# A change to a kernel

A Trainium2 kernel in raw Bass. Each change is traced through the code before it is run; then its result is given, and at the end why.

## The inputs

From the reference program:

~~~python
kernel_name = 'mk_macaron_d2_jaxref_r8_3f34ee'
~~~

The reference program's inputs, by name, type and shape:

~~~text
L0_attn_X: float32 [8, 256, 128]
L0_attn_Wq: float32 [128, 1024]
L0_attn_Wk: float32 [128, 256]
L0_attn_Wv: float32 [128, 256]
L0_attn_Wo: float32 [1024, 128]
L0_ffn_Wg: float32 [128, 8]
L0_ffn_bg: float32 [8]
L0_ffn_W0: float32 [8, 128, 512]
L0_ffn_b0: float32 [8, 512]
L0_ffn_W1: float32 [8, 128, 512]
L0_ffn_b1: float32 [8, 512]
L0_ffn_W2: float32 [8, 512, 128]
L0_ffn_b2: float32 [8, 128]
L1_attn_w: float32 [128]
L1_attn_u: float32 [128]
L1_attn_rk: float32 [128]
L1_attn_rv: float32 [128]
L1_attn_rr: float32 [128]
L1_attn_crk: float32 [128]
L1_attn_crr: float32 [128]
L1_attn_Wk: float32 [128, 128]
L1_attn_Wv: float32 [128, 128]
L1_attn_Wr: float32 [128, 128]
L1_attn_Wck: float32 [512, 128]
L1_attn_Wcv: float32 [128, 512]
L1_attn_Wcr: float32 [128, 128]
L1_attn_ln1_g: float32 [128]
L1_attn_ln1_b: float32 [128]
L1_attn_ln2_g: float32 [128]
L1_attn_ln2_b: float32 [128]
L1_ffn_W1: float32 [8, 128, 512]
L1_ffn_b1: float32 [8, 512]
L1_ffn_W2: float32 [8, 512, 128]
L1_ffn_b2: float32 [8, 128]
L1_ffn_gate_W: float32 [128, 8]
L1_ffn_shared_W: float32 [128, 128]
L1_ffn_shared_b: float32 [128]
L1_ffn_gamma: float32 [128]
L1_ffn_beta: float32 [128]
~~~

## The kernel

This version passes the check below. Parts that the changes do not touch are left out, as marked.

~~~python
import concourse.bass as bass
from concourse import mybir
from contextlib import ExitStack
F32 = mybir.dt.float32
R32 = mybir.dt.float32r
U32 = mybir.dt.uint32
I32 = mybir.dt.int32
ALU = mybir.AluOpType
ACT = mybir.ActivationFunctionType
AX = mybir.AxisListType
P = 128
B, T, D = 8, 256, 128
NT = B * T // P
NBLK = 4
TPB = NT // NBLK
BC = TPB * P
E = 8
HC = 4
EPS = 1e-5
TS = P
# ... lines 21 to 28 stand in the diff
HD, KVH = 64, 4
QW, SINK, WK = 29, 4, 60
QB = -(-T // QW)
KEYS = SINK + WK
ROWS = 4 * QW
LEFT = WK - QW
XAW = LEFT + QB * QW
QPAD = QB * QW
PADS = 8
HIDDEN = -(2.0 ** 126)
ATTN_COLS = 1024 + 256 + 256 + 1024
QCOL, KCOL, VCOL, OCOL = 0, 1024, 1280, 1536
MASKED = -3.0e38
TINY = 1.1754943508222875e-38
KW, VW, RW, CKW, CRW, CVW, RWKV_COLS = 0, 128, 256, 384, 896, 1024, 1536
C_W, C_U, C_RK, C_RV, C_RR, C_CRK, C_CRR, C_G1, C_B1, C_G2, C_B2, N_COLS = range(12)
NEG_INF = -1e38
class Moe:
    def __init__(self, name, gated):
        self.name, self.gated = name, gated
        self.ups = 2 if gated else 1
        self.cols = GLU_COLS if gated else MLP_COLS
        self.places = WSLOTS if gated else PLACES
        self.wcols = (self.ups + 1) * 512
        self.bias_lin = self.wcols
        self.bias_act = self.wcols + HC * (self.ups - 1)
        self.bias_out = self.bias_act + HC
        self.combine_scale = 0.5 if gated else 1.0
        self.func = ACT.Silu if gated else ACT.Gelu
def turns_of(slots, i):
    return len(range(i, NTILE, slots))
def signals_of_one_use(kind, what):
    if kind in ("glu", "mlp"):
        per = {"_up": HC * NTILE, "_act": HC * NTILE, "_hid": HC * NTILE, "_dn": HC * NTILE, "_gT": NTILE, "_xt": NTILE,
               "_ysb": NTILE, "_yT": NTILE, "_yo": NTILE, "_xn_out": 16 * NBLK, "_logits": 1, "_scattered": 16 * NTILE, "_incl": 1, "_offs": 1,
               "_te": 1, "_pos": 1, "_onehot": PIECES, "_table": 1, "_idx": 1, "_gap": 1, "_tanh": 1}
        places = WSLOTS if kind == "glu" else PLACES
        for i in range(places):
            per[f"_w_in{i}"] = 16 * turns_of(places, i)
        for i in range(XSLOTS):
            per[f"_xg_in{i}"] = 16 * turns_of(XSLOTS, i)
# ... lines 70 to 73 left out
OF_ONE_KIND = ("_act", "_shared", "_shared_act", "_out_var", "_out_rstd") + tuple(f"_w_in{i}" for i in range(PLACES)) + tuple(
# ... lines 75 to 77 left out
        self.kind, self.use, self.moe_use = kind, use, moe_use
# ... lines 79 to 82 left out
    def at(self, what, value):
        return value + (self.moe_use if self.shared(what) else self.use) * signals_of_one_use(self.kind, what)
def later(value):
    return not isinstance(value, int) or value > 0
def build_program(nc, x_in, glu_pack, glu_gate, glu_gate_b, mlp_pack, mlp_gate, mlp_shared, mlp_rows,
                  attn_pack, rwkv_pack, rwkv_cols, out, stages=("glu", "attn", "glu", "mlp", "rwkv", "mlp")):
    ctx = ExitStack()
    with ctx:
# ... lines 91 to 93 left out
        def sem(name):
            if name not in sems:
                sems[name] = ctx.enter_context(nc.semaphore(name))
            return sems[name]
        x_tok = sb("x_tok", [P, NT, D])
        ident = sb("ident", [P, P])
        one = sb("one", [P, 1])
        neghalf = sb("neghalf", [P, TPB])
        stats = sb("stats", [P, 3, TPB, 6])
        meanvar = sb("meanvar", [P, 3, TPB, 2])
        var_eps = sb("var_eps", [P, 3, TPB])
        rstd = sb("rstd", [P, 3, TPB])
        scale_in = sb("scale_in", [P, NBLK, TPB])
        shift_in = sb("shift_in", [P, NBLK, TPB])
        var2 = sb("var2", [P, 2, 2, TPB])
        rstd2 = sb("rstd2", [P, 2, 2, TPB])
        mix_cols = sb("mix_cols", [P, N_COLS])
        one_minus = sb("one_minus", [P, 5])
        half_u = sb("half_u", [P, 1])
        xn_tok = sb("xn_tok", [P, 2, TPB, D])
        xn_dram = nc.dram_tensor("xn_rows", [NT * P, D], F32)
        v_rows = nc.dram_tensor("v_rows", [2 * NBLK * 2 * XAW, 256], F32)
        y_dram = nc.dram_tensor("y_rows", [NTILE * TS, D], F32)
        banks = [ctx.enter_context(nc.psum_tensor(f"bank{i}", [P, 512], F32)) for i in range(8)]
# ... lines 118 to 124 stand in the diff
        def turned_out(j):
            return TURNS[2 * (j + OUT) % 3]
        OFFS, TOTS, TABLE = banks[4][:, 0:E], banks[4][:, E:2 * E], banks[4][:, 64:64 + NA]
        tri = sb("tri", [P, P])
        ones_sq = sb("ones_sq", [P, P])
        w8 = sb("w8", [P, E])
        not_first = sb("not_first", [P, E, NT])
        iota128 = sb("iota128", [P, P])
        tile_rows = sb("tile_rows", [P, NA])
        tile_at = sb("tile_at", [P, NTILE])
        code = sb("code", [P, 2 * NT])
        gate_raw = {"glu": sb("glu_gate_raw", [P, E]), "mlp": sb("mlp_gate_raw", [P, E])}
        gate_bias = sb("gate_bias", [P, E])
        shared_raw = sb("shared_raw", [P, D + 1])
        shared_row = sb("shared_row", [1, TPB * D])
        half_gamma = sb("half_gamma", [P, D])
        half_beta = sb("half_beta", [P, D])
        logits = sb("logits", [P, E, NT])
        top = sb("top", [P, 2, NT])
        first8 = sb("first8", [P, 2, NT])
        pick = sb("pick", [P, E, NT])
# ... lines 146 to 160 left out
        sidx = sb("sidx", [P, NA], U32)
        gidx = sb("gidx", [P, NA], U32)
        gap = sb("gap", [P, NT])
        tanh_gap = sb("tanh_gap", [P, NT])
        w_tok = sb("w_tok", [P, 2, NT])
        mask = sb("mask", [P, 3, KEYS], R32)
        ident_r = sb("ident_r", [P, P], R32)
        wo_raw = sb("wo_raw", [P, ATTN_COLS - OCOL])
        ah = sb("attn_hi", [P, OCOL], R32)
        al = sb("attn_lo", [P, OCOL], R32)
        row_at = sb("row_at", [P, 2])
        key_at = sb("key_at", [P, KEYS])
        seen = sb("seen", [P, 3, KEYS])
        def shared_place(*tensors):
            with ExitStack() as place:
                return [place.enter_context(nc.sbuf_tensor(n, s, d)) for n, s, d in tensors]
# ... lines 177 to 183 stand in the diff
        xa_h, xa_l, kd, vd, q_sb, k_sb, v_sb, y_sb, scores, probs, probsT, rowmax, rowsum, rowinv, wo_T = shared_place(
            ("xa_hi", [P, BC], R32), ("xa_lo", [P, BC], R32),
            ("kd", [P, 2, 2, XAW], F32), ("vd", [P, 2, TPB, 2, 2, HD], F32),
            ("q_sb", [P, 2, 2 * QB, 2, 4, QW], F32), ("k_sb", [P, 2, 2 * QB, 2, 2, KEYS], F32),
            ("v_sb", [P, 2, 2, QB, 2, P], F32), ("y_sb", [P, 2, 8, QPAD], F32),
            ("scores", [P, 2, 8, KEYS], F32), ("probs", [P, 4, 8, KEYS], F32), ("probsT", [P, 2, 4 * ROWS], F32),
            ("rowmax", [P, 2, 8], F32), ("rowsum", [P, 2, 8], F32), ("rowinv", [P, 4, 8], F32), ("wo_T", [P, BC], F32))
        zero_rows = y_in[:, 1, 0:2, :].rearrange("p t d -> p (t d)")
        attn_raw = y_in[:, 0, :, :].rearrange("p t d -> p (t d)")[:, 0:OCOL]
        rwkv_in = y_in[:, 0, :, :].rearrange("p t d -> p (t d)")[:, 0:RWKV_COLS]
        def overlapped(x):
            first = x[:, :, 0:WK]
            return bass.AP(first.tensor, first.offset, [list(first.ap[0]), list(first.ap[1]), [QW, QB], [1, WK]])
        (xa, xb_f, xin, kf, vf, rf, mm, t1, t2, ss, aa, qf, zf, relu, kc, sig, outs) = shared_place(
            ("xa", [P, 2, 2, T + 1], F32), ("xb", [P, 2, 2, T + 1], F32), ("xin", [P, NT, D], F32),
            ("kf", [P, B, T], F32), ("vf", [P, B, T], F32), ("rf", [P, B, T], F32), ("mm", [P, B, T + 1], F32),
# ... lines 200 to 218 left out
        def rstd_pool(pool, st, name, n, slot=0):
            pool.wait_ge(sem(st + name + "_var"), st.at(name + "_var", n + 1))
            pool.tensor_tensor(rstd[:, slot, :], var_eps[:, slot, :], neghalf[:, :], ALU.pow).then_inc(
# ... lines 222 to 226 left out
        def moments(v, st, name, src, slot=0):
            for t in range(TPB):
                ins = nc.vector.bn_stats(stats[:, slot, t, :], src(t))
            link(ins)
            for t in range(TPB):
                ins = nc.vector.bn_aggr(meanvar[:, slot, t, :], stats[:, slot, t, :])
            link(ins)
            nc.vector.tensor_scalar_add(var_eps[:, slot, :], meanvar[:, slot, :, 1], EPS).then_inc(
                sem(st + name + "_var"), 1)
        def normalise(v, st, name, src, n, slot=0, dst=None):
            v.wait_ge(sem(st + name + "_rstd"), st.at(name + "_rstd", n + 1))
            dst = dst or (lambda t: xn_tok[:, slot, t, :])
            for t in range(TPB):
                ins = nc.vector.tensor_scalar(dst(t), src(t), meanvar[:, slot, t, 0:1], rstd[:, slot, t:t + 1],
                                              ALU.subtract, ALU.mult)
            return ins
        def layernorm(v, st, name, src, n, dst=None):
# ... lines 244 to 246 left out
        def weight(m, j, first, count):
            at = (j % m.places) * m.cols + first
            return wt_flat[:, at:at + count]
        def tile_weights(sp, n, st, m, j):
            slot = j % m.places
            pack = glu_pack if m.gated else mlp_pack
# ... lines 253 to 255 left out
            sp.dma_start(weight(m, j, 0, m.cols), pack[:, bass.ds(e * m.cols, m.cols)]).then_inc(
                sem(st + f"_w_in{slot}"), 16)
        def zero_values(sp):
            sp.wait_ge(sem("zero_rows_set"), 1)
            runs = 2 * NBLK * 2
            for first, count in ((0, LEFT), (LEFT + T, XAW - LEFT - T)):
                sp.dma_start(bass.AP(v_rows, first * 256, [[XAW * 256, runs], [256, count], [1, 256]]),
                             zero_rows[0:runs, :].unsqueeze(1).broadcast_to([runs, count, 256])).then_inc(
                    sem("v_zero"), 16)
        def store(sp, n, st, m, j):
            sp.wait_ge(sem(st + "_yo"), st.at("_yo", j + 1))
            sp.dma_start(y_dram.ap()[TS * j:TS * (j + 1), :], yo[:, j, :]).then_inc(sem(st + "_scattered"), 16)
        def moe_sp(sp, n, st, m):
# ... lines 269 to 274 left out
            if n == 0:
                for t in range(TPB):
                    sp.dma_start(shared_row[0:1, t * D:(t + 1) * D], mlp_shared[:, D:D + 1].rearrange("d o -> o d"),
# ... lines 278 to 280 left out
            if not m.gated:
# ... lines 282 to 299 left out
        def gather(pool, n, st, m, j):
            slot = j % XSLOTS
            if j >= XSLOTS:
                pool.wait_ge(sem(st + "_gT"), st.at("_gT", j - XSLOTS + 1))
            pool.indirect_dma_start(
                out=xg[:, slot, :], out_offset=None, in_=xn_dram.ap()[:, :],
                in_offset=bass.IndirectOffsetOnAxis(ap=gidx[:, j:j + 1], axis=0)).then_inc(
                sem(st + f"_xg_in{slot}"), 16)
# ... lines 308 to 313 left out
        def scatter(pool, n, st, m, j):
            pool.wait_ge(sem(st + "_yo"), st.at("_yo", j + 1))
            pool.indirect_dma_start(
                out=y_dram.ap()[0:2 * NT * P, :], out_offset=bass.IndirectOffsetOnAxis(ap=sidx[:, j:j + 1], axis=0),
                in_=yo[:, j, :], in_offset=None, bounds_check=SLOTS_BASE - 1, oob_is_err=False).then_inc(
# ... lines 319 to 329 left out
        def moe_pool(pool, n, st, m):
# ... lines 331 to 336 left out
            for j in range(XSLOTS):
                gather(pool, n, st, m, j)
            for j in range(NTILE):
                if j + XSLOTS < NTILE:
                    gather(pool, n, st, m, j + XSLOTS)
                if m.gated and j >= BEHIND:
                    scatter(pool, n, st, m, j - BEHIND)
            if m.gated:
# ... lines 345 to 358 left out
        def moe_act(act, n, st, m):
            def enter(b):
                act.wait_ge(sem(st + "_xT"), st.at("_xT", b + 1))
                act.activation(xT_sb[:, b, :], TRS[b % 2][:, :], ACT.Copy).then_inc(sem(st + "_xT_sb"), 1)
            def norm(b):
                act.wait_ge(sem(st + "_in_shift"), st.at("_in_shift", b + 1))
                for t in range(TPB):
                    ins = act.activation(xm_tok[:, TPB * b + t, :], x_tok[:, TPB * b + t, :], ACT.Identity,
                                         bias=shift_in[:, b, t:t + 1], scale=scale_in[:, b, t:t + 1])
                ins.then_inc(sem(st + "_in_norm"), 1)
            norm(0)
            for b in range(NBLK):
                if b + 1 < NBLK:
                    norm(b + 1)
                enter(b)
            act.wait_ge(sem(st + "_gap"), st.at("_gap", 1))
            act.activation(tanh_gap[:, :], gap[:, :], ACT.Tanh, scale=0.5).then_inc(sem(st + "_tanh"), 1)
            if not m.gated:
                for b in range(NBLK):
                    act.wait_ge(sem(st + "_shared"), st.at("_shared", b + 1))
                    act.activation(sh_tok[:, TPB * b:TPB * (b + 1), :],
                                   banks[b][:, :].rearrange("p (t d) -> p t d", d=D), ACT.Gelu).then_inc(
                        sem(st + "_shared_act"), 1)
            (gated_tiles_act if m.gated else plain_tiles_act)(act, n, st, m)
# ... lines 383 to 414 stand in the diff
                act.wait_ge(sem(st + "_gT"), st.at("_gT", j + 1))
                if j >= 4:
                    act.wait_ge(sem(st + "_up"), st.at("_up", HC * (j - 3)))
                act.activation(xt[:, j % 4, :], turned_in(j), ACT.Copy).then_inc(sem(st + "_xt"), 1)
            def chunk(j, c):
                k = HC * j + c
                act.wait_ge(sem(st + "_up"), st.at("_up", HC * (j + 1)))
                if k >= HIDS:
                    act.wait_ge(sem(st + "_dn"), st.at("_dn", k - HIDS + 1))
                act.activation(hid[:, k % HIDS, :], banks[j % 3][:, c * TS:(c + 1) * TS], m.func,
                               bias=weight(m, j, m.bias_act + c, 1)).then_inc(sem(st + "_hid"), 1)
            def tile_out(j):
                act.wait_ge(sem(st + "_dn"), st.at("_dn", HC * (j + 1)))
                if j >= 3:
                    act.wait_ge(sem(st + "_yT"), st.at("_yT", j - 2))
                act.activation(yt[:, j % 3, :], YD[j % 2], ACT.Identity,
                               bias=weight(m, j, m.bias_out, 1)).then_inc(sem(st + "_ysb"), 1)
            tile_in(0)
            tile_in(1)
            for j in range(NTILE):
                if j + 2 < NTILE:
                    tile_in(j + 2)
                for c in range(HC):
                    chunk(j, c)
                if j:
                    tile_out(j - 1)
            tile_out(NTILE - 1)
        def moe_pe(pe, n, st, m):
            g = "glu" if m.gated else "mlp"
            def enter(b):
# ... lines 445 to 447 left out
                for t in range(TPB):
                    ins = nc.tensor.transpose(TRS[b % 2][:, t * P:(t + 1) * P], xm_tok[:, TPB * b + t, :], ident[:, :])
# ... lines 450 to 463 left out
            def warm(times):
                for _ in range(times):
                    nc.tensor.matmul(banks[4][:, 0:P], ident[:, :], ident[:, :], start=True, stop=True)
# ... lines 467 to 474 left out
            def shared(b):
                nc.tensor.matmul(banks[b][:, :], ones_sq[0:1, :], shared_row[0:1, :], start=True, stop=False)
                for t in range(TPB):
                    ins = nc.tensor.matmul(banks[b][:, t * P:(t + 1) * P], xT_sb[:, b, t * P:(t + 1) * P],
                                           shared_raw[:, 0:D], start=False, stop=t == TPB - 1)
                ins.then_inc(sem(st + "_shared"), 1)
            if not m.gated:
# ... lines 482 to 484 left out
            nc.tensor.matmul(TOTS, ones_sq[:, :], incl[:, :, NT - 1], start=True, stop=True).then_inc(
                sem(st + "_offs"), 1)
            if not m.gated:
                shared(1)
                shared(2)
            for i in range(PIECES):
                pe.wait_ge(sem(st + "_onehot"), st.at("_onehot", i + 1))
                for q in range(2 * NT // PIECES):
                    u = 2 * NT // PIECES * i + q
                    ins = nc.tensor.matmul(TABLE, oh_b[:, u, :], oh_a[:, u, :], start=u == 0, stop=u == 2 * NT - 1)
            ins.then_inc(sem(st + "_table"), 1)
            if not m.gated:
                shared(3)
            (gated_tiles_pe if m.gated else plain_tiles_pe)(pe, n, st, m)
        def gated_tiles_pe(pe, n, st, m):
# ... lines 500 to 545 stand in the diff
                slot = j % XSLOTS
                pe.wait_ge(sem(st + f"_xg_in{slot}"), st.at(f"_xg_in{slot}", 16 * (j // XSLOTS + 1)))
                if j == 2:
                    pe.wait_ge(sem(st + "_shared_act"), st.at("_shared_act", NBLK))
                if j - 3 >= OUT:
                    pe.wait_ge(sem(st + "_yo"), st.at("_yo", j - 2 - OUT))
                elif j >= 3:
                    pe.wait_ge(sem(st + "_xt"), st.at("_xt", j - 2))
                nc.tensor.transpose(turned_in(j), xg[:, slot, :], ident[:, :]).then_inc(sem(st + "_gT"), 1)
            def up(j, c):
                slot = j % m.places
                if c == 0:
                    pe.wait_ge(sem(st + "_xt"), st.at("_xt", j + 1))
                    pe.wait_ge(sem(st + f"_w_in{slot}"), st.at(f"_w_in{slot}", 16 * (j // m.places + 1)))
                    if j >= 3:
                        pe.wait_ge(sem(st + "_hid"), st.at("_hid", HC * (j - 2)))
                    else:
                        pe.wait_ge(sem(st + "_shared_act"), st.at("_shared_act", j + 1))
                nc.tensor.matmul(banks[j % 3][:, c * TS:(c + 1) * TS], weight(m, j, c * P, P), xt[:, j % 4, :],
                                 start=True, stop=True).then_inc(sem(st + "_up"), 1)
            def down(k):
                j, c = k // HC, k % HC
                pe.wait_ge(sem(st + "_hid"), st.at("_hid", k + 1))
                if c == 0 and j >= 2:
                    pe.wait_ge(sem(st + "_ysb"), st.at("_ysb", j - 1))
                nc.tensor.matmul(YD[j % 2], weight(m, j, 512 + c * P, P), hid[:, k % HIDS, :],
                                 start=c == 0, stop=c == HC - 1).then_inc(sem(st + "_dn"), 1)
            def tile_out(j):
                pe.wait_ge(sem(st + "_ysb"), st.at("_ysb", j + 1))
                if j + OUT >= NTILE:
                    pe.wait_ge(sem(st + "_yo"), st.at("_yo", j - 2))
                nc.tensor.transpose(turned_out(j), yt[:, j % 3, :], ident[:, :]).then_inc(sem(st + "_yT"), 1)
            tile_in(0)
            tile_in(1)
            for j in range(NTILE):
                for c in range(HC):
                    up(j, c)
                    k = HC * j + c - PLAG
                    if k >= 0:
                        down(k)
                    if c == 0 and j >= OUT:
                        tile_out(j - OUT)
                    if c == 2 and j + 2 < NTILE:
                        tile_in(j + 2)
            tile_out(NTILE - 4)
            for k in range(HC * NTILE - PLAG, HC * (NTILE - 1)):
                down(k)
            tile_out(NTILE - 3)
            for k in range(HC * (NTILE - 1), HC * NTILE):
                down(k)
            tile_out(NTILE - 2)
            tile_out(NTILE - 1)
        def masks(v):
            v.wait_ge(sem("tables_set"), 8)
            v.wait_ge(sem("ident_set"), 1)
            nc.vector.tensor_copy(ident_r[:, :], ident[:, :])
            for r in range(1, 4):
                link(nc.vector.tensor_scalar(row_at[:, 1:2], row_at[:, 0:1], float(QW), float(-QW),
                                             ALU.is_ge, ALU.mult))
                link(nc.vector.tensor_tensor(row_at[:, 0:1], row_at[:, 0:1], row_at[:, 1:2], ALU.add))
# ... lines 606 to 608 left out
            link(nc.vector.tensor_tensor(seen[:, 2, :], seen[:, 0, :], seen[:, 1, :], ALU.mult))
            for q in range(2):
                link(nc.vector.tensor_scalar(seen[:, q, :], key_at[:, :], float(SINK + LEFT - QW * q), None, ALU.is_ge))
                link(nc.vector.tensor_tensor(seen[:, q, :], seen[:, q, :], seen[:, 2, :], ALU.mult))
# ... lines 613 to 615 left out
            nc.vector.tensor_scalar(mask[:, :, :], seen[:, :, :], -1.0, -HIDDEN, ALU.add, ALU.mult).then_inc(
                sem("mask_ready"), 1)
        def constants(v):
            v.wait_ge(sem("small_in"), 16 * 9)
            nc.vector.tensor_scalar(one_minus[:, :], mix_cols[:, C_RK:C_RK + 5], -1.0, 1.0, ALU.mult, ALU.add)
# ... lines 621 to 624 left out
        def moe_dve(v, n, st, m):
# ... lines 626 to 630 left out
            def enter_norm(b):
                v.wait_ge(sem(st + "_in_rstd"), st.at("_in_rstd", b + 1))
                nc.vector.scalar_tensor_tensor(shift_in[:, b, :], meanvar[:, b % 2, :, 0], -1.0, scale_in[:, b, :],
                                               ALU.mult, ALU.mult).then_inc(sem(st + "_in_shift"), 1)
# ... lines 635 to 647 left out
            if m.gated:
                link(nc.vector.tensor_tensor(logits[:, :, :], lg, gate_bias[:, :].unsqueeze(2).broadcast_to(wide),
                                             ALU.add))
            else:
                link(nc.vector.tensor_copy(logits[:, :, :], lg))
            for k in range(2):
# ... lines 654 to 658 left out
                link(nc.vector.tensor_tensor(pick[:, :, :], pick[:, :, :], weights8, ALU.mult))
                link(nc.vector.tensor_reduce(first8[:, k, :], pick[:, :, :].rearrange(flip), AX.X, ALU.max))
                link(nc.vector.tensor_tensor(chosen[:, k, :, :], weights8, by_token(first8[:, k, :]), ALU.is_equal))
                if k == 0:
                    link(nc.vector.scalar_tensor_tensor(logits[:, :, :], chosen[:, 0, :, :], MASKED, logits[:, :, :],
                                                        ALU.mult, ALU.add))
            link(nc.vector.tensor_tensor(pick[:, :, :], chosen[:, 0, :, :], chosen[:, 1, :, :], ALU.add))
            ins = nc.vector.tensor_tensor_scan(incl[:, :, :].rearrange("p e t -> p (e t)"),
                                               not_first[:, :, :].rearrange("p e t -> p (e t)"),
                                               pick[:, :, :].rearrange("p e t -> p (e t)"), 0.0, ALU.mult, ALU.add)
# ... lines 669 to 672 left out
            link(nc.vector.tensor_scalar_add(over[:, :], TOTS, TS - 1.0))
            link(nc.vector.tensor_scalar(over[:, :], over[:, :], -TS, None, ALU.bitwise_and))
            link(nc.vector.tensor_tensor_scan(upto[:, :], ones_sq[:, 0:E], over[:, :], 0.0, ALU.mult, ALU.add))
# ... lines 676 to 679 left out
            link(nc.vector.tensor_tensor(room[:, :], OFFS, room[:, :], ALU.add))
            nc.vector.tensor_reduce(te_f[0:1, :], te_cmp[0:1, :, :], AX.X, ALU.add)
            link(nc.vector.tensor_tensor(rank[:, :, :], rank[:, :, :], room[:, :].unsqueeze(2).broadcast_to(wide),
                                         ALU.add))
            nc.vector.tensor_scalar_min(te_i[0:1, :], te_f[0:1, :], E - 1.0).then_inc(sem(st + "_te"), 1)
            for k in range(2):
                ins = nc.vector.tensor_tensor(place[:, k, :, :], chosen[:, k, :, :], rank[:, :, :], ALU.mult)
            link(ins)
            link(nc.vector.tensor_reduce(pos[:, :, :], place[:, :, :, :].rearrange("p k e t -> p k t e"), AX.X, ALU.add))
# ... lines 689 to 691 left out
            per = 2 * NT // PIECES
            for i in range(PIECES):
# ... lines 694 to 699 left out
                nc.vector.tensor_tensor(oh_a[:, us, :], eq_a[:, us, :], code[:, us].unsqueeze(2).broadcast_to(hi),
                                        ALU.mult).then_inc(sem(st + "_onehot"), 1)
            v.wait_ge(sem(st + "_table"), st.at("_table", 1))
            link(nc.vector.tensor_scalar(sidx[:, :], TABLE, -1.0, float(SLOTS_BASE), ALU.mult, ALU.add))
            nc.vector.tensor_scalar(gidx[:, :], sidx[:, :], NT * P - 1, None, ALU.bitwise_and).then_inc(sem(st + "_idx"), 1)
            if not m.gated:
                nc.vector.tensor_copy(pos_u[:, :], pos[:, :, :].rearrange("p k t -> p (k t)")).then_inc(sem(st + "_pos"), 1)
            v.wait_ge(sem(st + "_tanh"), st.at("_tanh", 1))
            s = 0.5 * m.combine_scale
            nc.vector.tensor_scalar(w_tok[:, 0, :], tanh_gap[:, :], s, s, ALU.mult, ALU.add)
            link(nc.vector.tensor_scalar(w_tok[:, 1, :], tanh_gap[:, :], -s, s, ALU.mult, ALU.add))
            if not m.gated:
                for b in range(NBLK):
                    tb = slice(TPB * b, TPB * (b + 1))
                    v.wait_ge(sem(st + "_shared_act"), st.at("_shared_act", b + 1))
                    nc.vector.tensor_scalar_mul(sh_tok[:, tb, :], sh_tok[:, tb, :], 0.5)
                    link(nc.vector.tensor_tensor(x_tok[:, tb, :], x_tok[:, tb, :],
                                                 half_beta[:, :].unsqueeze(1).broadcast_to([P, TPB, D]), ALU.add))
            if n == 0:
                constants(v)
# ... lines 720 to 734 stand in the diff
                    chunk(j, 1)
                if j >= late:
                    tile_out(j - late)
                if m.gated:
                    chunk(j, 2)
                    chunk(j, 3)
                if n == 0 and 8 <= j < 8 + 2 * OCOL // 512:
                    attn_weight(j - 8)
                if feeds(n) and 8 <= j < 8 + 11:
                    rwkv_weight(j - 8)
            for j in range(NTILE - late, NTILE):
                tile_out(j)
            def mixed(b):
                for k in range(2):
                    v.wait_ge(sem(st + f"_y_in{k}{b}"), st.at(f"_y_in{k}{b}", 16 if m.gated else 16 * TPB))
                    for t in range(TPB * b, TPB * (b + 1)):
                        onto = x_tok if m.gated else sh_tok
                        ins = nc.vector.scalar_tensor_tensor(onto[:, t, :], y_in[:, k, t, :], w_tok[:, k, t:t + 1],
                                                             onto[:, t, :], ALU.mult, ALU.add)
# ... lines 754 to 756 left out
            if m.gated:
# ... lines 758 to 763 left out
            def out_norm(b):
                tb = slice(TPB * b, TPB * (b + 1))
                spread = [P, TPB, D]
                link(normalise(v, st, "_out", lambda t: sh_tok[:, TPB * b + t, :], b, b % 2,
                               lambda t: sh_tok[:, TPB * b + t, :]))
                link(nc.vector.tensor_tensor(sh_tok[:, tb, :], sh_tok[:, tb, :],
                                             half_gamma[:, :].unsqueeze(1).broadcast_to(spread), ALU.mult))
                nc.vector.tensor_tensor(x_tok[:, tb, :], x_tok[:, tb, :], sh_tok[:, tb, :], ALU.add).then_inc(
# ... lines 772 to 779 left out
        ITEMS = [x for slot in attn_items(0) for x in slot]
# ... lines 781 to 787 left out
        def v_windows(i, s, h, first, count, width, step):
            at = ((h * NBLK + i) * 2 + s) * XAW + first
# ... lines 790 to 814 left out
        def attn_pool(pool, n, st, m):
# ... lines 816 to 824 left out
            def normal(u):
                pool.wait_ge(sem(st + "_rowinv"), st.at("_rowinv", u + 1))
                pr = probs[0:ROWS, u % 4, :, :]
                pool.tensor_tensor(pr, pr, rowinv[0:ROWS, u % 4, :].unsqueeze(2).broadcast_to([ROWS, 8, KEYS]),
                                   ALU.mult).then_inc(sem(st + "_probs"), 1)
# ... lines 830 to 837 left out
        def attn_act(act, n, st, m):
            def enter(i):
# ... lines 840 to 842 left out
                act.activation(xa_h[:, :], banks[7][:, :], ACT.Copy).then_inc(sem(st + "_xh"), 1)
            def project(i, item):
# ... lines 845 to 850 left out
                if kind == "Q":
# ... lines 852 to 854 left out
                    act.activation(own[:, :, 0:QB - 1, :], tok[:, :, 0:whole].rearrange("p s (q w) -> p s q w", w=QW),
                                   ACT.Copy, scale=HD ** -0.5)
                    ins = act.activation(own[:, :, QB - 1, 0:rest], tok[:, :, whole:T], ACT.Copy, scale=HD ** -0.5)
                else:
# ... lines 859 to 861 left out
                    for h in range(2):
                        ins = act.activation(vd[:, h, 2 * j:2 * j + 2, :, h, :], view[:, :, :, h, :], ACT.Copy)
# ... lines 864 to 870 left out
            def turned(u):
# ... lines 872 to 874 left out
                act.activation(probsT[:, u % 2, :], banks[2 + u % 2][:, 0:4 * ROWS], ACT.Copy).then_inc(
                    sem(st + "_probsT_read"), 1)
            def mixed(u):
# ... lines 878 to 881 left out
                act.activation(y_sb[:, :, :, q * QW:(q + 1) * QW].rearrange("p s j w -> p (s j) w"),
                               banks[4][:, 0:4 * ROWS].rearrange("p (g w) -> p g w", w=QW), ACT.Copy).then_inc(
                    sem(st + "_y_read"), 1)
            def leave(i):
                act.wait_ge(sem(st + "_wo_T"), st.at("_wo_T", i + 1))
                act.activation(wo_T[:, :], banks[7][:, :], ACT.Copy).then_inc(sem(st + "_wo_T_read"), 1)
# ... lines 888 to 891 left out
            for i in range(NBLK):
                for q in range(QB):
                    u = QB * i + q
                    slot = attn_items(i)[q] if i + 1 < NBLK else ()
                    if q == 1 and i + 1 < NBLK:
                        enter(i + 1)
                    for item in slot[0:1]:
                        project(i + 1, item)
                    exponent(u)
                    for item in slot[1:]:
# ... lines 902 to 914 left out
        def attn_pe(pe, n, st, m):
            def enter(i):
# ... lines 917 to 921 left out
                for t in range(TPB):
                    ins = nc.tensor.transpose(banks[7][:, t * P:(t + 1) * P], xn_tok[:, i % 2, t, :], ident[:, :])
                ins.then_inc(sem(st + "_xT"), 1)
            def project(i, item):
# ... lines 926 to 938 left out
                else:
                    first = (QCOL if kind == "Q" else KCOL) + j * P
                    c = slice(first, first + P)
# ... lines 942 to 961 left out
            def turn(u):
# ... lines 963 to 965 left out
                for g in range(4):
                    ins = nc.tensor.transpose(banks[2 + u % 2][:, g * ROWS:(g + 1) * ROWS],
                                              probs[0:ROWS, u % 4, 2 * g:2 * g + 2, :].rearrange("p h k -> p (h k)"),
                                              ident[0:ROWS, 0:ROWS])
# ... lines 970 to 984 left out
            def leave(i):
# ... lines 986 to 994 left out
                for t in range(TPB):
                    ins = nc.tensor.transpose(banks[7][:, t * P:(t + 1) * P], wo_T[:, t * P:(t + 1) * P], ident[:, :])
# ... lines 997 to 1026 left out
        def attn_dve(v, n, st, m):
# ... lines 1028 to 1071 left out
            def sums(u):
                v.wait_ge(sem(st + "_exp"), st.at("_exp", u + 1))
                link(nc.vector.tensor_reduce(rowsum[0:ROWS, u % 2, :], probs[0:ROWS, u % 4, :, :], AX.X, ALU.add))
# ... lines 1075 to 1078 left out
            def leave(i):
                v.wait_ge(sem(st + "_wo"), st.at("_wo", i + 1))
                xb = x_tok[:, TPB * i:TPB * (i + 1), :]
                nc.vector.tensor_tensor(xb, xb, banks[7][:, :].rearrange("p (t d) -> p t d", d=D),
                                        ALU.add).then_inc(x_done(n), 1)
# ... lines 1084 to 1134 left out
        def rwkv_pool(pool, n, st, m):
# ... lines 1136 to 1142 left out
            def residual(b):
                pool.wait_ge(sem(st + "_in_rstd"), st.at("_in_rstd", b + 1))
                for t in range(TPB):
                    ins = pool.tensor_scalar(xin[:, TPB * b + t, :], x_tok[:, TPB * b + t, :], meanvar[:, b % 2, t, 0:1],
                                             rstd2[:, b % 2, 0, t:t + 1], ALU.subtract, ALU.mult)
                ins.then_inc(sem(st + "_xin"), 1)
            def sum_and_difference(b):
                pool.wait_ge(sem(st + "_aa"), st.at("_aa", b + 1))
                pool.tensor_tensor(zf[:, seqs(b), :], vf[:, seqs(b), :], aa[:, seqs(b), 0:T], ALU.subtract)
                pool.tensor_tensor(vf[:, seqs(b), :], vf[:, seqs(b), :], aa[:, seqs(b), 0:T], ALU.add).then_inc(
# ... lines 1153 to 1155 left out
            def outer_residual(b):
                pool.wait_ge(sem(st + "_x1"), st.at("_x1", b + 1))
                xb, x1 = x_tok[:, TPB * b:TPB * (b + 1), :], xin[:, TPB * b:TPB * (b + 1), :]
                pool.tensor_tensor(xb, xb, x1, ALU.add).then_inc(sem(st + "_x_x1"), 1)
# ... lines 1160 to 1171 left out
        def rwkv_act(act, n, st, m):
            def enter(b):
# ... lines 1174 to 1176 left out
                act.activation(xa[:, b % 2, :, 1:T + 1], two(banks[6][:, :]), ACT.Identity, scale=mix_cols[:, C_G1:C_G1 + 1],
                               bias=mix_cols[:, C_B1:C_B1 + 1]).then_inc(sem(st + "_xa"), 1)
            def take(b, j):
                dst, scale = ((kf, 1.0), (vf, 0.25), (rf, 1.0))[j]
                act.wait_ge(sem(st + "_kvr"), st.at("_kvr", 3 * b + j + 1))
                act.activation(dst[:, seqs(b), :], two(banks[j][:, :]), ACT.Copy, scale=scale).then_inc(
# ... lines 1183 to 1197 left out
            def second(b):
                act.wait_ge(sem(st + "_xbT"), st.at("_xbT", b + 1))
                if b >= 2:
                    act.wait_ge(sem(st + "_ck"), st.at("_ck", HC * (b - 1)))
                act.activation(xb_f[:, b % 2, :, 1:T + 1], two(banks[6][:, :]), ACT.Identity,
                               scale=mix_cols[:, C_G2:C_G2 + 1], bias=mix_cols[:, C_B2:C_B2 + 1]).then_inc(
                    sem(st + "_xb"), 1)
            def squares(b, c):
                k = HC * b + c
# ... lines 1207 to 1277 left out
        def rwkv_pe(pe, n, st, m):
# ... lines 1279 to 1281 left out
            def turned(dst, src):
                for t in range(TPB):
                    ins = nc.tensor.transpose(dst[:, t * P:(t + 1) * P], src(t), ident[:, :])
# ... lines 1285 to 1309 left out
            def up(b, c):
                k = HC * b + c
# ... lines 1312 to 1328 left out
            def down(b, c):
                k = HC * b + c
                pe.wait_ge(sem(st + "_kc"), st.at("_kc", k + 1))
                if c == 0 and b:
                    pe.wait_ge(sem(st + "_out"), st.at("_out", b))
                for t in range(TPB):
                    ins = nc.tensor.matmul(banks[5][:, t * P:(t + 1) * P], kc[:, k % 4, t * P:(t + 1) * P],
                                           cv_w[:, c * P:(c + 1) * P], start=c == 0 and t == 0,
                                           stop=c == HC - 1 and t == TPB - 1)
                ins.then_inc(sem(st + "_cv"), 1)
# ... lines 1339 to 1360 left out
            for b in range(NBLK):
# ... lines 1362 to 1366 left out
                down(b, 0)
                up(b, 2)
                down(b, 1)
# ... lines 1370 to 1372 left out
                down(b, 2)
                down(b, 3)
        CLIPS = [(0, 0), (1, 0), (0, 1), (2, 0), (1, 1), (3, 0), (2, 1), (3, 1)]
        def rwkv_dve(v, n, st, m):
            w_cols = mix_cols[:, C_W:C_W + 1].broadcast_to([P, T])
            def stats_in(b):
# ... lines 1379 to 1388 left out
                nc.vector.tensor_scalar(var2[:, b % 2, 1, :], meanvar[:, b % 2, :, 1], 1.0 + EPS, EPS * EPS, ALU.mult,
                                        ALU.add).then_inc(sem(st + "_in_var"), 1)
            def norm_in(b):
# ... lines 1392 to 1394 left out
                for t in range(TPB):
                    ins = nc.vector.tensor_scalar(xn_tok[:, 0, t, :], x_tok[:, TPB * b + t, :],
                                                  meanvar[:, b % 2, t, 0:1], rstd2[:, b % 2, 1, t:t + 1],
                                                  ALU.subtract, ALU.mult)
# ... lines 1399 to 1403 left out
            def peaks(b):
# ... lines 1405 to 1407 left out
                for s in range(2 * b, 2 * b + 2):
                    ins = nc.vector.tensor_tensor_scan(mm[:, s, 1:T + 1], kf[:, s, :], w_cols, NEG_INF, ALU.max, ALU.add)
# ... lines 1410 to 1412 left out
            def sums(b):
                v.wait_ge(sem(st + "_decay0"), st.at("_decay0", b + 1))
                for s in range(2 * b, 2 * b + 2):
                    ins = nc.vector.tensor_tensor_scan(ss[:, s, 1:T + 1], t1[:, s, :], t2[:, s, :], 1.0, ALU.mult, ALU.add)
# ... lines 1417 to 1421 left out
            def mixes(b):
                v.wait_ge(sem(st + "_decay1"), st.at("_decay1", b + 1))
                v.wait_ge(sem(st + "_kvr_read"), st.at("_kvr_read", 3 * b + 2))
                link(nc.vector.tensor_tensor(t2[:, seqs(b), :], t2[:, seqs(b), :], vf[:, seqs(b), :], ALU.mult))
                for s in range(2 * b, 2 * b + 2):
                    ins = nc.vector.tensor_tensor_scan(aa[:, s, 1:T + 1], t1[:, s, :], t2[:, s, :], 0.0, ALU.mult, ALU.add)
                ins.then_inc(sem(st + "_aa"), 1)
            def gated(b):
# ... lines 1430 to 1432 left out
                link(nc.vector.tensor_tensor(z, z, qf[:, seqs(b), :], ALU.mult))
                link(nc.vector.tensor_tensor(z, z, vf[:, seqs(b), :], ALU.add))
                v.wait_ge(sem(st + "_gate"), st.at("_gate", b + 1))
                nc.vector.scalar_tensor_tensor(z, rf[:, seqs(b), :], 1.0, z, ALU.add, ALU.mult).then_inc(sem(st + "_z"), 1)
            def first_sum(b):
# ... lines 1438 to 1440 left out
                nc.vector.tensor_tensor(x1, x1, banks[7][:, :].rearrange("p (t d) -> p t d", d=D), ALU.add).then_inc(
# ... lines 1442 to 1449 left out
            def leave(b):
                v.wait_ge(sem(st + "_cv"), st.at("_cv", HC * (b + 1)))
                v.wait_ge(sem(st + "_sig"), st.at("_sig", b + 1))
                nc.vector.scalar_tensor_tensor(outs[:, b % 2, :], sig[:, b % 2, :], 1.0, banks[5][:, :], ALU.add,
                                               ALU.mult).then_inc(sem(st + "_out"), 1)
# ... lines 1455 to 1457 left out
                nc.vector.tensor_tensor(xb, xb, outs[:, b % 2, :].rearrange("p (t d) -> p t d", d=D), ALU.add).then_inc(
# ... lines 1459 to 1477 left out
            gated(0)
# ... lines 1479 to 1484 left out
            gated(1)
# ... lines 1486 to 1491 left out
            gated(2)
# ... lines 1493 to 1496 left out
            gated(3)
# ... lines 1498 to 1508 left out
        def _(sp):
# ... lines 1510 to 1517 left out
            sp.dma_start(half_gamma[:, :], mlp_rows[0:1, :].broadcast_to([P, D])).then_inc(sem("small_in"), 16)
            sp.dma_start(half_beta[:, :], mlp_rows[1:2, :].broadcast_to([P, D])).then_inc(sem("small_in"), 16)
# ... lines 1520 to 1530 left out
        def _(pool):
            pool.memset(ident[:, :], 0.0).then_inc(sem("ident_zero"), 1)
# ... lines 1533 to 1535 left out
            pool.affine_select(out=ident[:, :], in_=ident[:, :], compare_op=ALU.not_equal, fill=1.0, base=0,
                               pattern=[[-1, P]], channel_multiplier=1).then_inc(sem("ident_set"), 1)
# ... lines 1538 to 1548 left out
            pool.iota(tile_at[:, :], pattern=[[TS, NTILE]], base=0, channel_multiplier=0,
# ... lines 1550 to 1564 left out
            pe.wait_ge(sem("ident_set"), 1)
# ... lines 1566 to 1574 left out
def _layout(i):
# ... lines 1576 to 1580 left out
    def pack(ups, down, biases):
        per = []
        for e in range(E):
            down_e = down[e].reshape(HC, 128, 128).transpose(1, 0, 2).reshape(128, 512)
# ... lines 1585 to 1589 left out
    wq = a("L0_attn_Wq").reshape(D, 2, 2, 4, HD).transpose(0, 1, 3, 2, 4).reshape(D, 1024)
    wo = a("L0_attn_Wo").reshape(2, 2, 4, HD, D).transpose(1, 3, 0, 2, 4).reshape(D, 1024)
    attn = np.concatenate([wq, a("L0_attn_Wk"), a("L0_attn_Wv"), wo], axis=1)
    cv = a("L1_attn_Wcv").T.reshape(HC, 128, 128).transpose(1, 0, 2).reshape(128, 512)
# ... lines 1594 to 1603 left out
def kernel(**inputs):
# ... lines 1605 to 1610 left out
    args.append(nc.dram_tensor("out", (B, T, D), F32, kind="ExternalOutput").ap())
    build_program(nc, *args)
    return run_bass_kernel_spmd(nc, [arrays], core_ids=[0]).results[0]["out"]
~~~

## The check

Each version is built for the chip and then run in the instruction-level simulator with its race detector on. The run must end, and the outputs must be finite and agree with the reference within bounds. A version can fail by a data race, a semaphore race, a deadlock, NaN or inf, wrong values, a read of memory that it has not written, or a refusal by the build. The simulator fills memory that was never written with NaN and refuses most reads of bytes that still belong to an earlier tile.

## Change 1, to the kernel above

~~~diff
--- before.py
+++ after.py
@@ -21,8 +21,9 @@
 NTILE = (2 * NT * P + E * (TS - 1)) // TS
 NA = -(-NTILE // 2) * 2
 SLOTS_BASE = 2 * NT * P
-WSLOTS, XSLOTS, PIECES, LAG = 5, 6, 4, 3
+WSLOTS, XSLOTS, PIECES = 5, 6, 4
 BEHIND = 3
+UPS, GLAG, GOUT = 8, 5, 3
 PLACES, PLAG, PBEHIND, OUT, HIDS = 7, 7, 8, 4, 12
 GLU_COLS = 3 * 512 + 2 * HC + 1
 MLP_COLS = 2 * 512 + HC + 1
@@ -118,7 +119,11 @@
         TRS = banks[6:8]
         TR = TRS[0]
         YD = [banks[4][:, 0:TS], banks[5][:, 0:TS]]
-        XT, YO = banks[6][:, 0:TS], banks[7][:, 0:TS]
+        XTS = [banks[6][:, 0:TS], banks[6][:, TS:2 * TS]]
+        YOS = [banks[7][:, 0:TS], banks[7][:, TS:2 * TS]]
+        def up_place(k):
+            first = k % UPS // 4 * 2 * TS
+            return banks[k % 4][:, first:first + 2 * TS]
         TURNS = [banks[6][:, 0:TS], banks[3][:, 0:TS], banks[7][:, 0:TS]]
         def turned_in(j):
             return TURNS[(2 * j - 3) % 3]
@@ -177,7 +182,7 @@
         xm_tok, xT_sb, wt, eq_a, oh_a, oh_b, xg, xt, act_ring, hid, yt, yo, y_in, sh_tok, mix_w, cv_w = shared_place(
             ("xm_tok", [P, NT, D], F32), ("xT_sb", [P, NBLK, BC], F32), ("weights", [P, WSLOTS, GLU_COLS], F32),
             ("eq_a", [P, 2 * NT, NA], F32), ("oh_a", [P, 2 * NT, NA], R32), ("oh_b", [P, 2 * NT, P], R32),
-            ("xg", [P, XSLOTS, D], F32), ("xt", [P, 4, TS], F32), ("act_ring", [P, 4, TS], F32),
+            ("xg", [P, XSLOTS, D], F32), ("xt", [P, 4, TS], F32), ("act_ring", [P, UPS, TS], F32),
             ("hid", [P, HIDS, TS], F32), ("yt", [P, 3, TS], F32), ("yo", [P, NTILE, D], F32),
             ("y_in", [P, 2, NT, D], F32), ("sh_tok", [P, NT, D], F32),
             ("mix_w", [P, 2, 1024], F32), ("cv_w", [P, 512], F32))
@@ -383,32 +388,34 @@
         def gated_tiles_act(act, n, st, m):
             def tile_in(j):
                 act.wait_ge(sem(st + "_gT"), st.at("_gT", j + 1))
-                if j >= 2:
-                    act.wait_ge(sem(st + "_up"), st.at("_up", HC * (j - 1)))
-                act.activation(xt[:, j % 2, :], XT, ACT.Copy).then_inc(sem(st + "_xt"), 1)
+                if j >= 4:
+                    act.wait_ge(sem(st + "_up"), st.at("_up", HC * (j - 3)))
+                act.activation(xt[:, j % 4, :], XTS[j % 2], ACT.Copy).then_inc(sem(st + "_xt"), 1)
             def chunk(j, c):
                 k = HC * j + c
                 act.wait_ge(sem(st + "_up"), st.at("_up", k + 1))
-                if k >= 4:
-                    act.wait_ge(sem(st + "_hid"), st.at("_hid", k - 3))
-                act.activation(act_ring[:, k % 4, :], banks[k % 4][:, 0:TS], m.func,
+                if k >= UPS:
+                    act.wait_ge(sem(st + "_hid"), st.at("_hid", k - UPS + 1))
+                act.activation(act_ring[:, k % UPS, :], up_place(k)[:, 0:TS], m.func,
                                bias=weight(m, j, m.bias_act + c, 1)).then_inc(sem(st + "_act"), 1)
             def tile_out(j):
                 act.wait_ge(sem(st + "_dn"), st.at("_dn", HC * (j + 1)))
-                if j >= 2:
-                    act.wait_ge(sem(st + "_yT"), st.at("_yT", j - 1))
-                act.activation(yt[:, j % 2, :], YD[j % 2], ACT.Identity,
+                if j >= 3:
+                    act.wait_ge(sem(st + "_yT"), st.at("_yT", j - 2))
+                act.activation(yt[:, j % 3, :], YD[j % 2], ACT.Identity,
                                bias=weight(m, j, m.bias_out, 1)).then_inc(sem(st + "_ysb"), 1)
             tile_in(0)
+            tile_in(1)
             for j in range(NTILE):
                 chunk(j, 0)
                 chunk(j, 1)
-                if j + 1 < NTILE:
-                    tile_in(j + 1)
+                if j + 2 < NTILE:
+                    tile_in(j + 2)
                 chunk(j, 2)
-                if j:
-                    tile_out(j - 1)
+                if j >= 2:
+                    tile_out(j - 2)
                 chunk(j, 3)
+            tile_out(NTILE - 2)
             tile_out(NTILE - 1)
         def plain_tiles_act(act, n, st, m):
             def tile_in(j):
@@ -500,46 +507,51 @@
             def tile_in(j):
                 slot = j % XSLOTS
                 pe.wait_ge(sem(st + f"_xg_in{slot}"), st.at(f"_xg_in{slot}", 16 * (j // XSLOTS + 1)))
-                if j:
-                    pe.wait_ge(sem(st + "_xt"), st.at("_xt", j))
-                nc.tensor.transpose(XT, xg[:, slot, :], ident[:, :]).then_inc(sem(st + "_gT"), 1)
+                if j >= 2:
+                    pe.wait_ge(sem(st + "_xt"), st.at("_xt", j - 1))
+                nc.tensor.transpose(XTS[j % 2], xg[:, slot, :], ident[:, :]).then_inc(sem(st + "_gT"), 1)
             def up(j, c):
                 k, slot = HC * j + c, j % m.places
                 if c == 0:
                     pe.wait_ge(sem(st + "_xt"), st.at("_xt", j + 1))
                     pe.wait_ge(sem(st + f"_w_in{slot}"), st.at(f"_w_in{slot}", 16 * (j // m.places + 1)))
-                if k >= 4:
-                    pe.wait_ge(sem(st + "_hid"), st.at("_hid", k - 3))
-                nc.tensor.matmul(banks[k % 4][:, TS:2 * TS], weight(m, j, c * P, P), xt[:, j % 2, :],
+                if k >= UPS:
+                    pe.wait_ge(sem(st + "_hid"), st.at("_hid", k - UPS + 1))
+                nc.tensor.matmul(up_place(k)[:, TS:2 * TS], weight(m, j, c * P, P), xt[:, j % 4, :],
                                  start=True, stop=True)
-                nc.tensor.matmul(banks[k % 4][:, 0:TS], weight(m, j, 512 + c * P, P), xt[:, j % 2, :],
+                nc.tensor.matmul(up_place(k)[:, 0:TS], weight(m, j, 512 + c * P, P), xt[:, j % 4, :],
                                  start=True, stop=True).then_inc(sem(st + "_up"), 1)
             def down(k):
                 j, c = k // HC, k % HC
                 pe.wait_ge(sem(st + "_hid"), st.at("_hid", k + 1))
                 if c == 0 and j >= 2:
                     pe.wait_ge(sem(st + "_ysb"), st.at("_ysb", j - 1))
-                nc.tensor.matmul(YD[j % 2], weight(m, j, 1024 + c * P, P), hid[:, k % 4, :],
+                nc.tensor.matmul(YD[j % 2], weight(m, j, 1024 + c * P, P), hid[:, k % UPS, :],
                                  start=c == 0, stop=c == HC - 1).then_inc(sem(st + "_dn"), 1)
             def tile_out(j):
                 pe.wait_ge(sem(st + "_ysb"), st.at("_ysb", j + 1))
-                if j:
-                    pe.wait_ge(sem(st + "_yo"), st.at("_yo", j))
-                nc.tensor.transpose(YO, yt[:, j % 2, :], ident[:, :]).then_inc(sem(st + "_yT"), 1)
+                if j >= 2:
+                    pe.wait_ge(sem(st + "_yo"), st.at("_yo", j - 1))
+                nc.tensor.transpose(YOS[j % 2], yt[:, j % 3, :], ident[:, :]).then_inc(sem(st + "_yT"), 1)
             tile_in(0)
             for j in range(NTILE):
                 for c in range(HC):
                     up(j, c)
-                    k = HC * j + c - LAG
+                    k = HC * j + c - GLAG
                     if k >= 0:
                         down(k)
-                    if c == 0 and j >= 2:
-                        tile_out(j - 2)
-                    if c == 1 and j + 1 < NTILE:
-                        tile_in(j + 1)
+                    if c == 0 and j == 0:
+                        tile_in(1)
+                    if c == 0 and j >= GOUT:
+                        tile_out(j - GOUT)
+                    if c == 1 and j + 2 < NTILE:
+                        tile_in(j + 2)
+            for k in range(HC * NTILE - GLAG, HC * (NTILE - 1)):
+                down(k)
+            tile_out(NTILE - 3)
+            for k in range(HC * (NTILE - 1), HC * NTILE):
+                down(k)
             tile_out(NTILE - 2)
-            for k in range(HC * NTILE - LAG, HC * NTILE):
-                down(k)
             tile_out(NTILE - 1)
         def plain_tiles_pe(pe, n, st, m):
             def tile_in(j):
@@ -720,15 +732,15 @@
             def chunk(j, c):
                 k = HC * j + c
                 v.wait_ge(sem(st + "_act"), st.at("_act", k + 1))
-                if k >= 4:
-                    v.wait_ge(sem(st + "_dn"), st.at("_dn", k - 3))
+                if k >= UPS:
+                    v.wait_ge(sem(st + "_dn"), st.at("_dn", k - UPS + 1))
                 nc.vector.scalar_tensor_tensor(
-                    hid[:, k % 4, :], banks[k % 4][:, TS:2 * TS], weight(m, j, m.bias_lin + c, 1),
-                    act_ring[:, k % 4, :], ALU.add, ALU.mult).then_inc(sem(st + "_hid"), 1)
+                    hid[:, k % UPS, :], up_place(k)[:, TS:2 * TS], weight(m, j, m.bias_lin + c, 1),
+                    act_ring[:, k % UPS, :], ALU.add, ALU.mult).then_inc(sem(st + "_hid"), 1)
             def tile_out(j):
                 v.wait_ge(sem(st + "_yT"), st.at("_yT", j + 1))
-                nc.vector.tensor_copy(yo[:, j, :], YO if m.gated else turned_out(j)).then_inc(sem(st + "_yo"), 1)
-            late = 2 if m.gated else OUT
+                nc.vector.tensor_copy(yo[:, j, :], YOS[j % 2] if m.gated else turned_out(j)).then_inc(sem(st + "_yo"), 1)
+            late = GOUT if m.gated else OUT
             for j in range(NTILE):
                 if m.gated:
                     chunk(j, 0)
~~~

### Trace

1. Hunks in order.
- Constants: `LAG` goes; `UPS, GLAG, GOUT = 8, 5, 3` arrive.
- PSUM names: `XT`, `YO` become the pairs `XTS` (bank 6, columns 0:128 and 128:256) and `YOS` (bank 7, likewise). `up_place(k)` gives half of bank `k % 4`.
- `act_ring` grows from 4 to 8 slots.
- `gated_tiles_act`: `xt` ring 4, `act_ring` ring 8, `yt` ring 3, `tile_in` two ahead, `tile_out` two behind.
- `gated_tiles_pe`: waits on `_xt`, `_hid` and `_yo` relax; down lag 5, output lag 3, new tail.
- `moe_dve`: `hid` and `act_ring` modulo 8, `YOS`, `late = GOUT`.

2. Sizes. NT = 16, NTILE = (4096 + 1016) // 128 = 39, 156 chunks. `act_ring` gains 4 × 512 = 2048 bytes a partition. The printed tensors of its group come to about 145.6 KB, but part of the fixed allocation and of the other groups is left out, so no total can be formed; the growth is small. `hid` has 12 slots and uses 8; `xt` has 4, `yt` has 3. All indices fit. `up_place` ends at column 256 + 256 = 512, inside the bank.

3. Start of the PE and ACT streams: is there a cycle? PE does `tile_in(0)`, `up(0,0)` (waits `_xt` 1), then `tile_in(1)`. ACT does `tile_in(0)`, then `tile_in(1)`, which waits `_gT` 2. PE needs only `_xt` 1 to reach that transpose. Next, PE `tile_in(2)` after `up(0,1)` waits `_xt` 1, already met. ACT reaches its `tile_in(2)` after chunks 0 and 1, which need `_up` 2. No cycle.

4. Middle trip j = 10. PE `up(10,0)`, k = 40, waits `_hid` 33, then `down(35)` waits `_hid` 36, then `tile_out(7)` waits `_ysb` 8 and `_yo` 6. ACT made `_ysb` 8 in trip 9 after chunk 38, from `_dn` 32. DVE made `_yo` 6 in trip 8. ACT `tile_out(8)` in trip 10 waits `_dn` 36, given by `down(35)`, and `_yT` 7, given in PE trip 9. DVE chunk 40 waits `_dn` 33, and `down(32)` came at k = 37. All of these come earlier.

5. Last trips. The loop's downs end at 155 − 5 = 150. The tail does `down(151)`, `tile_out(36)`, downs 152 to 155, `tile_out(37)`, `tile_out(38)`. ACT gives `_ysb` 37 in trip 38 from `_dn` 148; its two trailing `tile_out` calls need `_dn` 152 and 156. DVE's loop covers outputs 0 to 35 and its tail covers 36 to 38. Totals stay 156, 156 and 39 as in `signals_of_one_use`. Deadlock is closed on the printed lines.

6. Are ring bytes reused too early? `xt` slot j % 4 waits `_up` HC·(j−3), the last up of tile j−4. `act_ring` slot k % 8 waits `_hid` k−7, after chunk k−8 was read. `hid` waits `_dn` k−7, the read of k−8. `yt` waits `_yT` j−2, the transpose of tile j−3. Each value is exactly right. The refill wait for the weight slots stands in lines left out, so whether it covers ACT's later bias read cannot be told.

7. Accumulate flags: can `start=True` in one half harm the other? The Trainium skill's PSUM page says `first_mm` clears the bits of the whole bank, not data. Every up is two matmuls, each `start=True, stop=True`, and adds nothing later. The accumulating `YD` groups lie alone in banks 4 and 5. Values survive this.

8. Now the two halves of one bank: can PE write one while ACT or DVE reads the other? `up_place(0)` is bank 0 columns 0:256 and `up_place(4)` is bank 0 columns 256:512. Before the change, up(4) waited `_hid` 1, so ACT and DVE had both finished with bank 0. Now `if k >= UPS` skips any such wait for k = 4. What PE has passed by then is `_xt` 2 and the weights of tile 1; the downs start only at k = 5, after up(5).

9. ACT's chunk 0 waits only `_up` 1 and reads bank 0 `[0:TS]`; DVE's chunk 0 then reads bank 0 `[TS:2 * TS]` after `_act` 1. Does `_xt` 2 order ACT's chunk 0 before up(4)? No: ACT calls `tile_in(1)` before `chunk(0, 0)`. So PE's up(4) is unordered against both reads. All partitions are involved, so bank and quadrants coincide.

10. Does a later trip close it by the downs? At k = 44, PE's preceding instruction is `down(38)`, waiting `_hid` 39, so chunks up to 38 are done. Bank 0 then holds chunk 40 in its other half, whose ACT and DVE reads are not covered by `_hid` 39. The direct wait is `_hid` 37. Nothing orders them; the pattern repeats for almost every k.

11. Does sharing a bank at disjoint columns matter? The Trainium skill's PSUM page says that two engines on one bank and quadrant at once raise a collision, disjoint columns included, and corrupt the reads. The plain path matches that rule: its `chunk` waits `_up` HC·(j+1), the whole bank's writes, before ACT reads.

12. Other shared banks. PE's `tile_in(j)` waits `_xt` j−1, and that wait alone lets it write `XTS[j % 2]` in bank 6 while ACT reads tile j−1 from the other half. Does an up save it? `tile_in(2)` follows `up(0,1)`, which needed only `_xt` 1, while ACT may still be copying tile 1 from columns 128:256. Open. `tile_out(j)` waits `_yo` j−1, so DVE may still be copying tile j−1 from bank 7. Open as well. The old single-place waits (`_xt` j, `_yo` j) closed both.

13. Weighing. Lifetimes, counts and progress hold, and values would be right if banks were not shared. Three bank conflicts between engines are left unordered: bank 6 at `tile_in(2)`, banks 0 to 3 from up(4), bank 7 from the second `tile_out`. They stand from the first gated stage on. The forecast is a race report for a PSUM bank conflict; the remaining doubt is whether the detector judges by bank or by bytes.

Verdict before the run: it fails with a data race (chance of passing: 22 in 100).

### Result

The version failed with a data race.

~~~text
PsumBankConflict: PSUM bank conflict (core 0): Activation READ(bank6) and the earlier PE WRITE(bank6) both use PSUM bank 6, partitions 0-31, and nothing orders them: the earlier instruction is PE instruction #95 and engine Activation is only synchronized with PE instructions through #92.
Prior Instruction I-7644 :  PE Matmult wait:S[moe_xt]>=1 out=[dt.float32@bank6_set:[[512, 128], [1, 128]]] in=[dt.float32@ident_set:[[128, 128], [1, 128]], dt.float32@xg_set+256:[[768, 128], [1, 128]]] start_tensor_calc=True stop_tensor_calc=True is_transpose=True tile_size=(128, 128) tile_position=(0, 0)  update:S[moe_gT]++1
Current Instruction I-4073 : ACT Activation wait:S[moe_gT]>=2 out=[dt.float32@xt_set+128:[[512, 128], [1, 128]]] in=[dt.float32@bank6_set+128:[[512, 128], [1, 128]], 0, 1, 0] func=ActivationFunctionType.Copy  update:S[moe_xt]++1
~~~

## Trying a fix

Step 12 found this: PE #95, waiting `moe_xt` 1, is `tile_in(2)`; ACT, synchronized only through #92, waits `moe_gT` 2 and copies tile 1 from `bank6+128`. The repair orders whole banks, including bank 7 at the tail and banks 0 to 3 from steps 8 to 10.

~~~diff
--- before.py
+++ after.py
@@ -123,6 +123,6 @@
         YOS = [banks[7][:, 0:TS], banks[7][:, TS:2 * TS]]
         def up_place(k):
-            first = k % UPS // 4 * 2 * TS
-            return banks[k % 4][:, first:first + 2 * TS]
+            first = k % 2 * 2 * TS
+            return banks[k // 2 % 4][:, first:first + 2 * TS]
         TURNS = [banks[6][:, 0:TS], banks[3][:, 0:TS], banks[7][:, 0:TS]]
         def turned_in(j):
@@ -394,5 +394,5 @@
             def chunk(j, c):
                 k = HC * j + c
-                act.wait_ge(sem(st + "_up"), st.at("_up", k + 1))
+                act.wait_ge(sem(st + "_up"), st.at("_up", k // 2 * 2 + 2))
                 if k >= UPS:
                     act.wait_ge(sem(st + "_hid"), st.at("_hid", k - UPS + 1))
@@ -508,6 +508,6 @@
                 slot = j % XSLOTS
                 pe.wait_ge(sem(st + f"_xg_in{slot}"), st.at(f"_xg_in{slot}", 16 * (j // XSLOTS + 1)))
-                if j >= 2:
-                    pe.wait_ge(sem(st + "_xt"), st.at("_xt", j - 1))
+                if j:
+                    pe.wait_ge(sem(st + "_xt"), st.at("_xt", j))
                 nc.tensor.transpose(XTS[j % 2], xg[:, slot, :], ident[:, :]).then_inc(sem(st + "_gT"), 1)
             def up(j, c):
@@ -517,5 +517,5 @@
                     pe.wait_ge(sem(st + f"_w_in{slot}"), st.at(f"_w_in{slot}", 16 * (j // m.places + 1)))
                 if k >= UPS:
-                    pe.wait_ge(sem(st + "_hid"), st.at("_hid", k - UPS + 1))
+                    pe.wait_ge(sem(st + "_hid"), st.at("_hid", k // 2 * 2 - UPS + 2))
                 nc.tensor.matmul(up_place(k)[:, TS:2 * TS], weight(m, j, c * P, P), xt[:, j % 4, :],
                                  start=True, stop=True)
@@ -531,6 +531,6 @@
             def tile_out(j):
                 pe.wait_ge(sem(st + "_ysb"), st.at("_ysb", j + 1))
-                if j >= 2:
-                    pe.wait_ge(sem(st + "_yo"), st.at("_yo", j - 1))
+                if j:
+                    pe.wait_ge(sem(st + "_yo"), st.at("_yo", j))
                 nc.tensor.transpose(YOS[j % 2], yt[:, j % 3, :], ident[:, :]).then_inc(sem(st + "_yT"), 1)
             tile_in(0)
@@ -732,5 +732,5 @@
             def chunk(j, c):
                 k = HC * j + c
-                v.wait_ge(sem(st + "_act"), st.at("_act", k + 1))
+                v.wait_ge(sem(st + "_act"), st.at("_act", k // 2 * 2 + 2))
                 if k >= UPS:
                     v.wait_ge(sem(st + "_dn"), st.at("_dn", k - UPS + 1))
~~~

Chunks 2i and 2i+1 now share a bank: PE writes both, ACT reads both, DVE reads both, then PE refills. `_xt` j and `_yo` j make banks 6 and 7 single file. Rings, lags and signal totals stay. The later waits could close a cycle, but each counts work already issued: `down(k - 5)` needs only complete pairs at most through k - 4. The remaining risk is the left-out weight refill wait or a left-out bank user. Chance of passing: 86 in 100.

The patched version passed the check.

The run confirms that the reported pair is gone and no other fault shows; the patched version was not run on a chip. It cures the fault and keeps the rings and lags. It gives up overlap between the halves of `XTS` and of `YOS`. No hunk was tested alone. The forecast's refill and bank-user risks rest on left-out lines.

## Why change 1 failed

The deciding rule is the one the Trainium skill's PSUM page states: two engines on one bank and quadrant collide even at disjoint columns. Before the change the waits `_xt` j, `_yo` j and `_hid` k − 3 each let PE return to a bank only after its last reader. The same page says a collision raises an error and mostly gives the reader wrong data, so an overlap on a chip would do harm (not run).

The trace in hindsight. One number is false: step 4 gives ACT's `tile_out(8)` a wait on `_yT` 7, given in PE trip 9, but the line waits for `j - 2` = 6, given in PE trip 8. Its conclusion, that the wait is met earlier, stands. Step 12 decided it, with the pair of tiles 1 and 2 in bank 6. The result settles step 13's doubt: the detector judges by bank, since columns 0 and 128 do not overlap.

The other two conflicts were not run to a report. The patched version orders both. For steps 8 to 10, `up_place` puts chunks 2i and 2i + 1 in one bank, and ACT and DVE each wait for the whole pair. PE's first return to bank 0, at k = 8, waits `_hid` 2. For bank 7, `tile_out(j)` waits `_yo` j. Steps 2 and 6 leave the space total and the weight refill open on left-out lines.

To carry over. When buffers share a PSUM bank, check that any two accesses by different engines to the same bank and quadrant are ordered, also at disjoint columns and also when both are reads. A wait that protects only the bytes being reused is not enough: here it also had to cover the other engine's read of the neighbouring half.
